# A change to a kernel

A Trainium2 kernel in Tile. Each change is traced through the code before it is run; then its result is given, and at the end why.

## The inputs

From the reference program:

~~~python
kernel_name = 'mk_xattn_ffn_d1_seqx_r4_3b9cda'
~~~

The reference program's inputs, by name, type and shape:

~~~text
x: float32 [8, 256, 512]
ctx_2048: float32 [8, 256, 512]
mask_Bx1x2048_fk1: float32 [8, 1, 512]
L0_xattn_Wq: float32 [256, 256]
L0_xattn_bq: float32 [256]
L0_xattn_Wk: float32 [256, 256]
L0_xattn_bk: float32 [256]
L0_xattn_Wv: float32 [256, 256]
L0_xattn_bv: float32 [256]
L0_ffn_router_w: float32 [8, 512]
L0_ffn_shared_gate: float32 [352, 512]
L0_ffn_shared_up: float32 [352, 512]
L0_ffn_shared_down: float32 [512, 352]
L0_ffn_w_gate: float32 [8, 352, 512]
L0_ffn_w_up: float32 [8, 352, 512]
L0_ffn_w_down: float32 [8, 512, 352]
~~~

## The kernel

This version passes the check below.

~~~python
from collections import deque
from contextlib import ExitStack
import concourse.bass as bass
import concourse.tile as tile
from concourse import mybir
from concourse.masks import make_identity
from concourse._compat import with_exitstack
F32 = mybir.dt.float32
BF16 = mybir.dt.bfloat16
AF = mybir.ActivationFunctionType
ALU = mybir.AluOpType
AX = mybir.AxisListType
PSUM = bass.MemoryType.PSUM
P = 128
B, C, T = 8, 256, 512
HEADS, HD = 16, 16
E, I = 8, 352
NKC = T // P
ICH = [(0, 128), (128, 128), (256, 96)]
BIG = 1.0e6
EPS = 1e-5
NG = 4
NSTEP = 4
@with_exitstack
def xattn_ffn_kernel(
    ctx: ExitStack,
    tc: tile.TileContext,
    x: bass.AP,
    src: bass.AP,
    mask: bass.AP,
    Wq: bass.AP,
    bq: bass.AP,
    Wk: bass.AP,
    bk: bass.AP,
    Wv: bass.AP,
    bv: bass.AP,
    router_w: bass.AP,
    shared_gate: bass.AP,
    shared_up: bass.AP,
    shared_down: bass.AP,
    w_gate: bass.AP,
    w_up: bass.AP,
    w_down: bass.AP,
    out: bass.AP,
):
    nc = tc.nc
    def pool(name, bufs, **kw):
        return ctx.enter_context(tc.tile_pool(name=name, bufs=bufs, **kw))
    const = pool("const", 1)
    wts = pool("wts", 1)
    one = pool("one", 1)
    two = pool("two", 2)
    three = pool("three", 3)
    four = pool("four", 4)
    ps_s = pool("ps_s", 2, space=PSUM)
    ps_av = pool("ps_av", 1, space=PSUM)
    ps_m = pool("ps_m", 3, space=PSUM)
    turn = [0]
    def evacuate(dst, ps):
        turn[0] ^= 1
        if turn[0]:
            nc.vector.tensor_copy(dst, ps)
        else:
            nc.scalar.copy(dst, ps)
    ident = const.tile([P, P], F32, name="ident")
    make_identity(nc, ident)
    negid = const.tile([P, P], F32, name="negid")
    nc.vector.tensor_scalar(negid, ident, -1.0, None, ALU.mult)
    rowis = const.tile([P, 32], F32, name="rowis")
    nc.vector.tensor_reduce(rowis, ident.rearrange("p (j r) -> p r j", j=4), AX.X, ALU.add)
    R16, R17, R18 = (rowis[:, r : r + 1] for r in (16, 17, 18))
    colq = const.tile([P, NG], F32, name="colq")
    colk = const.tile([P, NG], F32, name="colk")
    ck = const.tile([P, 1], F32, name="ck")
    ak = const.tile([P, 1], F32, name="ak")
    cq = const.tile([P, 1], F32, name="cq")
    aq = const.tile([P, 1], F32, name="aq")
    nc.vector.memset(colq, 0.0)
    nc.vector.memset(colk, 0.0)
    for col, bias in ((colq, bq), (colk, bk)):
        by_head = bias.rearrange("(g j d) -> j d g", j=4, d=HD)
        for j in range(4):
            nc.sync.dma_start(out=col[32 * j : 32 * j + HD, :], in_=by_head[j])
    nc.vector.tensor_scalar(cq, R16, -1.0, None, ALU.mult)
    nc.vector.tensor_sub(aq, R16, R17)
    nc.vector.tensor_scalar(aq, aq, BIG, None, ALU.mult)
    nc.vector.tensor_add(ck, R16, R17)
    nc.vector.tensor_add(ck, ck, R18)
    nc.vector.tensor_add(ak, ck, R17)
    nc.vector.tensor_scalar(ak, ak, -1.0, 1.0, ALU.mult, ALU.add)
    nc.vector.tensor_scalar(colq, colq, 0.25, aq, ALU.mult, ALU.add)
    nc.vector.tensor_scalar(colk, colk, ck, None, ALU.add)
    sel = const.tile([P, 4, 32], F32, name="sel")
    pack = const.tile([P, 4, HD], F32, name="pack")
    ident_j = ident.rearrange("p (j r) -> p j r", j=4)
    for odd in range(2):
        r = HD * (1 - odd)
        nc.vector.tensor_copy(sel[:, odd::2, :], ident_j[:, odd::2, r : r + 1].to_broadcast([P, 2, 32]))
        nc.vector.tensor_copy(pack[:, odd::2, :], ident_j[:, odd::2, HD * odd : HD * odd + HD])
    sel = sel.rearrange("p j r -> p (j r)")
    pack = pack.rearrange("p j d -> p (j d)")
    mhalf = const.tile([P, 2], F32, name="mhalf")
    nc.gpsimd.memset(mhalf, -0.5)
    rank = const.tile([P, E], F32, name="rank")
    for e in range(E):
        nc.gpsimd.memset(rank[:, e : e + 1], float(E - e))
    bvb = const.tile([P, C], F32, name="bvb")
    nc.sync.dma_start(out=bvb, in_=bv.partition_broadcast(P))
    NM = []
    for i in range(2):
        nm = const.tile([P, NSTEP, P], F32, name=f"nm{i}")
        nc.gpsimd.memset(nm, 0.0)
        NM.append(nm)
    WqT = wts.tile([P, 2, NG, 4, 32], F32, name="WqT")
    WkT = wts.tile([P, 2, NG, 4, 32], F32, name="WkT")
    WvT = wts.tile([P, 2, C], F32, name="WvT")
    nc.gpsimd.memset(WqT, 0.0)
    nc.gpsimd.memset(WkT, 0.0)
    def load_square(W):
        nat = four.tile([P, 2, C], F32, tag="acc", name="wnat")
        nc.sync.dma_start(out=nat, in_=W.rearrange("(o p) c -> p o c", p=P))
        pt = ps_m.tile([P, 2, 2, P], F32, tag="mm", name="pt")
        for kc in range(2):
            for oh in range(2):
                nc.tensor.transpose(pt[:, kc, oh, :], nat[:, oh, kc * P : (kc + 1) * P], ident)
        return pt.rearrange("p k o c -> p k (o c)")
    pt = load_square(Wq)
    for kc in range(2):
        nc.scalar.mul(
            WqT[:, kc, :, :, 0:HD].rearrange("p g j d -> p (g j) d"),
            pt[:, kc, :].rearrange("p (h d) -> p h d", d=HD),
            0.25,
        )
    pt = load_square(Wk)
    for kc in range(2):
        nc.vector.tensor_copy(
            WkT[:, kc, :, :, 0:HD].rearrange("p g j d -> p (g j) d"),
            pt[:, kc, :].rearrange("p (h d) -> p h d", d=HD),
        )
    pt = load_square(Wv)
    nc.scalar.copy(WvT, pt)
    mnat = one.tile([B * 4, P], F32, name="mnat")
    nc.sync.dma_start(out=mnat, in_=mask.rearrange("b o (c p) -> (b o c) p", p=P))
    mcol = const.tile([P, B * 4], F32, name="mcol")
    pt = ps_m.tile([P, B * 4], F32, tag="mm", name="pt")
    nc.tensor.transpose(pt, mnat, ident[: B * 4, : B * 4])
    nc.vector.tensor_copy(mcol, pt)
    guT = wts.tile([P, E, 2, NKC, I], BF16, name="guT")
    dT = wts.tile([P, E, 3, T], BF16, name="dT")
    sguT = wts.tile([P, 2, NKC, I], F32, name="sguT")
    sdT = wts.tile([P, 3, T], F32, name="sdT")
    rT = wts.tile([P, NKC, E], F32, name="rT")
    def load_router():
        nat = four.tile([E, T], F32, tag="acc", name="wnat")
        nc.sync.dma_start(out=nat, in_=router_w)
        pt = ps_m.tile([P, NKC, E], F32, tag="mm", name="pt")
        for kc in range(NKC):
            nc.tensor.transpose(pt[:, kc, :], nat[:, kc * P : (kc + 1) * P], ident[:E, :E])
        nc.vector.tensor_copy(rT, pt)
    def weight_thunks():
        def up_rows(W, dst, ic):
            i0, n = ICH[ic]
            nat = four.tile([P, T], F32, tag="acc", name="wnat")
            nc.sync.dma_start(out=nat[:n, :], in_=W[i0 : i0 + n, :])
            def go():
                pt = ps_m.tile([P, NKC, P], F32, tag="mm", name="pt")
                for kc in range(NKC):
                    nc.tensor.transpose(pt[:, kc, :n], nat[:n, kc * P : (kc + 1) * P], ident[:n, :n])
                evacuate(dst[:, :, i0 : i0 + n], pt[:, :, :n])
            return go
        def down_rows(W, dst, hc):
            nat = four.tile([P, I], F32, tag="acc", name="wnat")
            nc.sync.dma_start(out=nat, in_=W[hc * P : (hc + 1) * P, :])
            def go():
                pt = ps_m.tile([P, 3, P], F32, tag="mm", name="pt")
                for ic, (i0, n) in enumerate(ICH):
                    nc.tensor.transpose(pt[:n, ic, :], nat[:, i0 : i0 + n], ident)
                cols = slice(hc * P, (hc + 1) * P)
                evacuate(dst[:, 0:2, cols], pt[:, 0:2, :])
                evacuate(dst[: ICH[2][1], 2, cols], pt[: ICH[2][1], 2, :])
            return go
        def of(gate, up, down, gu, d):
            for m, W in ((0, gate), (1, up)):
                for ic in range(3):
                    yield lambda W=W, m=m, ic=ic: up_rows(W, gu[:, m], ic)
            for hc in range(NKC):
                yield lambda hc=hc: down_rows(down, d, hc)
        todo = list(of(shared_gate, shared_up, shared_down, sguT, sdT))
        for e in range(E):
            todo += of(w_gate[e], w_up[e], w_down[e], guT[:, e], dT[:, e])
        ahead = deque()
        def one_more():
            while todo and len(ahead) < 2:
                ahead.append(todo.pop(0)())
            ahead.popleft()()
        return [load_router] + [one_more] * len(todo)
    def norm_stats(rows, n, tag):
        mv = two.tile([P, n, 2], F32, tag=f"mv{tag}", name="mv")
        for i in range(n):
            st = two.tile([P, 6], F32, tag=f"st{tag}", name="st")
            nc.vector.bn_stats(st, rows[i])
            nc.vector.bn_aggr(mv[:, i, :], st)
        ve = two.tile([P, n], F32, tag=f"ve{tag}", name="ve")
        nc.vector.tensor_scalar(ve, mv[:, :, 1], EPS, None, ALU.add)
        rs = two.tile([P, n], F32, tag=f"rs{tag}", name="rs")
        nc.gpsimd.tensor_tensor(rs, ve, mhalf[:, :n], ALU.pow)
        return mv, rs
    S = {}
    def load_batch(b):
        xt = two.tile([P, 2, T], F32, tag="x", name=f"x{b}")
        nc.sync.dma_start(out=xt, in_=x[b].rearrange("(h p) t -> p h t", p=P))
        mb = two.tile([P, T], F32, tag="mb", name=f"mb{b}")
        nc.sync.dma_start(out=mb, in_=mask[b, 0].partition_broadcast(P))
        ct = one.tile([P, 2, T], F32, tag="ctx", name=f"ctx{b}")
        nc.sync.dma_start(out=ct, in_=src[b].rearrange("(h p) t -> p h t", p=P))
        S[b] = {"x": xt, "mb": mb, "ctx": ct}
    def start_batch(b):
        s = S[b]
        xt, mb, ct = s["x"], s["mb"], s["ctx"]
        mbq = one.tile([P, T], F32, tag="mbq", name=f"mbq{b}")
        mbk = one.tile([P, T], F32, tag="mbk", name=f"mbk{b}")
        nc.vector.tensor_scalar(mbq, mb, cq, None, ALU.add)
        nc.vector.tensor_scalar(mbk, mb, ak, ck, ALU.mult, ALU.add)
        mv, rs = norm_stats([xt[:, i, :] for i in range(2)], 2, "a")
        xm = one.tile([P, 2, T], F32, tag="xm", name=f"xm{b}")
        for i in range(2):
            nc.gpsimd.tensor_mul(ct[:, i, :], ct[:, i, :], mb)
            nc.vector.tensor_scalar(
                xm[:, i, :], xt[:, i, :], mv[:, i, 0:1], rs[:, i : i + 1], ALU.subtract, ALU.mult
            )
            nc.gpsimd.tensor_mul(xm[:, i, :], xm[:, i, :], mb)
        s.update(mbq=mbq, mbk=mbk, xm=xm)
    def project_v(b):
        V = two.tile([P, 4, HEADS // 2, 3, HD], F32, tag="V", name=f"V{b}")
        nc.gpsimd.memset(V[:, :, :, 1, :].rearrange("p s h d -> p (s h) d"), 1.0)
        ct = S[b]["ctx"]
        by_pair = lambda t: t.rearrange("p (h o d) -> p o h d", o=2, d=HD)
        for sc in range(4):
            ps = ps_m.tile([P, C], F32, tag="mm", name="psv")
            for kc in range(2):
                nc.tensor.matmul(
                    ps, ct[:, kc, sc * P : (sc + 1) * P], WvT[:, kc, :], start=(kc == 0), stop=(kc == 1)
                )
            for odd in range(2):
                nc.vector.scalar_tensor_tensor(
                    V[:, sc, :, 2 * odd, :],
                    by_pair(bvb)[:, odd], mcol[:, b * 4 + sc : b * 4 + sc + 1], by_pair(ps)[:, odd],
                    ALU.mult, ALU.add,
                )
        S[b]["V"] = V
    QK = {}
    def project_qk(G):
        b, g = divmod(G, NG)
        s = S[b]
        got = []
        for nm, W, rhs, mbx, col in (
            ("q", WqT, s["xm"], s["mbq"], colq),
            ("k", WkT, s["ctx"], s["mbk"], colk),
        ):
            ps = ps_m.tile([P, T], F32, tag="mm", name="ps" + nm)
            for kc in range(2):
                nc.tensor.matmul(
                    ps, W[:, kc, g].rearrange("p j r -> p (j r)"), rhs[:, kc, :], start=(kc == 0), stop=(kc == 1)
                )
            t = three.tile([P, T], F32, tag=nm, name=f"{nm}{G}")
            nc.vector.scalar_tensor_tensor(t, mbx, col[:, g : g + 1], ps, ALU.mult, ALU.add)
            got.append(t)
        QK[G] = tuple(got)
    def row_max(G, tci, half):
        q, k = QK[G]
        ps = ps_s.tile([P, 2, T], F32, tag="s", name="s1")
        for jj in range(2):
            r = slice(32 * (2 * half + jj), 32 * (2 * half + jj) + 32)
            nc.tensor.matmul(ps[:, jj, :], q[r, tci * P : (tci + 1) * P], k[r, :], start=True, stop=True)
        c0 = 64 * half + 18
        nc.vector.reduce_max(NM[G % 2][:, tci, c0 : c0 + 33 : 32], ps, axis=AX.X)
    def take_max(G):
        q, _ = QK[G]
        ps = ps_m.tile([P, T], F32, tag="mm", name="psn")
        for tci in range(NSTEP):
            nc.tensor.matmul(ps[:, tci * P : (tci + 1) * P], NM[G % 2][:, tci, :], negid, start=True, stop=True)
        nc.vector.tensor_add(q, q, ps)
    ET = {}
    def exp_scores(G, sc, half):
        q, k = QK[G]
        if (G, sc) not in ET:
            ET[G, sc] = {}
        ps = ps_s.tile([P, 2, T], F32, tag="s", name="s2")
        for jj in range(2):
            r = slice(32 * (2 * half + jj), 32 * (2 * half + jj) + 32)
            nc.tensor.matmul(ps[:, jj, :], k[r, sc * P : (sc + 1) * P], q[r, :], start=True, stop=True)
        e = three.tile([P, 2, T], F32, tag="e", name="e")
        nc.scalar.activation(e, ps, AF.Exp)
        ET[G, sc][half] = e
    AVT = {}
    def attend(G, sc):
        b, g = divmod(G, NG)
        V = S[b]["V"]
        if sc == 0:
            AVT[G] = ps_av.tile([P, T], F32, tag="av", name="av")
        et = ET.pop((G, sc))
        for j in (2, 3, 0, 1):
            nc.tensor.matmul(
                AVT[G][32 * j : 32 * j + 32, :],
                V[:, sc, 2 * g + j // 2, j % 2 : j % 2 + 2, :].rearrange("p o d -> p (o d)"),
                et[j // 2][:, j % 2, :],
                start=(sc == 0),
                stop=(sc == NSTEP - 1),
            )
    UT = {}
    def divide(G):
        b = G // NG
        u = two.tile([P, T], F32, tag="u", name=f"u{G}")
        nc.scalar.copy(u, AVT.pop(G))
        ps = ps_m.tile([P, T], F32, tag="mm", name="psd")
        nc.tensor.matmul(ps, sel, u, start=True, stop=True)
        rd = one.tile([P, T], F32, tag="rd", name="rd")
        nc.vector.reciprocal(rd, ps)
        nc.gpsimd.tensor_mul(rd, rd, S[b]["mb"])
        nc.gpsimd.tensor_mul(u, u, rd)
        UT[G] = u
    def residual(b, tt):
        s = S[b]
        ps = ps_m.tile([P, T], F32, tag="mm", name="psx")
        for i in range(2):
            nc.tensor.matmul(
                ps[64 * i : 64 * i + 64, :], pack, UT.pop(4 * b + 2 * tt + i), start=True, stop=True
            )
        acc = four.tile([P, T], F32, tag="acc", name=f"acc{b}_{tt}")
        nc.vector.tensor_add(acc, s["x"][:, tt, :], ps)
        mv, rs = norm_stats([acc], 1, "f")
        xn = one.tile([P, T], F32, tag="xn", name="xn")
        nc.vector.tensor_scalar(xn, acc, mv[:, 0, 0:1], rs[:, 0:1], ALU.subtract, ALU.mult)
        nc.gpsimd.tensor_add(acc, acc, xn)
        s["acc", tt] = acc
        s["xn", tt] = xn
    def turn_tokens(b, tt):
        s = S[b]
        xn = s.pop(("xn", tt))
        if tt == 0:
            s["xT"] = two.tile([P, NKC, C], F32, tag="xT", name=f"xT{b}")
            s["xTb"] = two.tile([P, NKC, C], BF16, tag="xTb", name=f"xTb{b}")
        ps = ps_m.tile([P, NKC, P], F32, tag="mm", name="pst")
        for kc in range(NKC):
            nc.tensor.transpose(ps[:, kc, :], xn[:, kc * P : (kc + 1) * P], ident)
        cols = slice(tt * P, (tt + 1) * P)
        nc.scalar.copy(s["xT"][:, :, cols], ps)
        nc.gpsimd.tensor_copy(s["xTb"][:, :, cols], s["xT"][:, :, cols])
    def route(b):
        xT = S[b]["xT"]
        sm = lambda nm, n=E: two.tile([P, 2, n], F32, tag="r_" + nm, name=nm)
        wide = lambda t: t.to_broadcast([P, 2, E])
        ps = ps_m.tile([P, 2, E], F32, tag="mm", name="psr")
        for tt in range(2):
            for kc in range(NKC):
                nc.tensor.matmul(
                    ps[:, tt, :], xT[:, kc, tt * P : (tt + 1) * P], rT[:, kc, :],
                    start=(kc == 0), stop=(kc == NKC - 1),
                )
        w = sm("w")
        nc.vector.tensor_copy(w, ps)
        m = sm("m", 1)
        nc.vector.reduce_max(m[:, :, 0], w, axis=AX.X)
        nc.vector.tensor_sub(w, w, wide(m))
        nc.scalar.activation(w, w, AF.Exp)
        nc.vector.reduce_sum(m[:, :, 0], w, axis=AX.X)
        nc.vector.reciprocal(m, m)
        nc.vector.tensor_mul(w, w, wide(m))
        left = w
        hits = []
        rank2 = rank.rearrange("p (o e) -> p o e", o=1).to_broadcast([P, 2, E])
        for i in range(2):
            best = sm("best", 1)
            hit = sm(f"hit{i}")
            nc.vector.reduce_max(best[:, :, 0], left, axis=AX.X)
            nc.vector.tensor_tensor(hit, left, wide(best), ALU.is_equal)
            nc.vector.tensor_mul(hit, hit, rank2)
            first = sm("first", 1)
            nc.vector.reduce_max(first[:, :, 0], hit, axis=AX.X)
            nc.vector.tensor_tensor(hit, hit, wide(first), ALU.is_equal)
            hits.append(hit)
            if i == 0:
                left = sm("left")
                nc.vector.scalar_tensor_tensor(left, hit, -2.0, w, ALU.mult, ALU.add)
        nc.vector.tensor_add(hits[0], hits[0], hits[1])
        comb16 = two.tile([P, 2, E], BF16, tag="r_comb16", name="comb16")
        nc.vector.tensor_mul(comb16, w, hits[0])
        comb = sm("comb")
        nc.vector.tensor_scalar(comb, comb16, 0.5, None, ALU.mult)
        S[b]["comb"] = comb
    def gate_up(b, gu, xT, dt, tag):
        h = two.tile([P, 3, C], dt, tag="h" + tag, name="h", bufs=1 if dt == F32 else 2)
        def product(ps, m, ic):
            i0, n = ICH[ic]
            for kc in range(NKC):
                nc.tensor.matmul(
                    ps, gu[:, m, kc, i0 : i0 + n], xT[:, kc, :], start=(kc == 0), stop=(kc == NKC - 1)
                )
        pg = ps_m.tile([P, 2, C], F32, tag="mm", name="pg")
        pu = ps_m.tile([P, 2, C], F32, tag="mm", name="pu")
        for m, ps in ((0, pg), (1, pu)):
            for ic in range(2):
                product(ps[:, ic, :], m, ic)
        th = two.tile([P, 2, C], F32, tag="th", name="th")
        nc.scalar.activation(th, pg, AF.Tanh, scale=0.5)
        nc.vector.scalar_tensor_tensor(h[:, 0:2, :], th, 1.0, pu, ALU.add, ALU.mult)
        n = ICH[2][1]
        pgu = ps_m.tile([P, 2, C], F32, tag="mm", name="pgu")
        for m in range(2):
            product(pgu[:n, m, :], m, 2)
        th = two.tile([P, C], F32, tag="th", name="th")
        nc.scalar.activation(th[:n, :], pgu[:n, 0, :], AF.Tanh, scale=0.5)
        nc.vector.scalar_tensor_tensor(h[:n, 2, :], th[:n, :], 1.0, pgu[:n, 1, :], ALU.add, ALU.mult)
        return h
    def down(b, h, d, e):
        s = S[b]
        for tt in range(2):
            ps = ps_m.tile([P, T], F32, tag="mm", name="psy")
            for ic, (i0, n) in enumerate(ICH):
                nc.tensor.matmul(
                    ps, h[:n, ic, tt * P : (tt + 1) * P], d[:n, ic, :], start=(ic == 0), stop=(ic == 2)
                )
            acc = s["acc", tt]
            scale = 0.5 if e is None else s["comb"][:, tt, e : e + 1]
            nc.vector.scalar_tensor_tensor(acc, ps, scale, acc, ALU.mult, ALU.add)
    def ffn_thunks(b):
        hs = {}
        def gu_of(e):
            s = S[b]
            if e is None:
                hs[e] = gate_up(b, sguT, s["xT"], F32, "s")
            else:
                hs[e] = gate_up(b, guT[:, e], s["xTb"], BF16, "")
        def down_of(e):
            down(b, hs.pop(e), sdT if e is None else dT[:, e], e)
        def store():
            for tt in range(2):
                nc.sync.dma_start(out=out[b, tt * P : (tt + 1) * P, :], in_=S[b]["acc", tt])
            del S[b]
        units = [None] + list(range(E))
        todo = [lambda: gu_of(None), lambda: route(b)]
        for before, e in zip(units, units[1:]):
            todo += [lambda e=e: gu_of(e), lambda e=before: down_of(e)]
        return todo + [lambda: down_of(units[-1]), store]
    last = B * NG
    queue = deque()
    def fill(steps):
        n = -(-len(queue) // max(steps, 1))
        for _ in range(n):
            queue.popleft()()
    load_batch(0)
    start_batch(0)
    project_qk(0)
    project_qk(1)
    project_v(0)
    for st in range(NSTEP):
        for half in range(2):
            row_max(0, st, half)
    take_max(0)
    queue.extend(weight_thunks())
    steps_left = NG * NSTEP
    for G in range(last + 1):
        b, g = divmod(G, NG)
        for st in range(NSTEP):
            if G < last:
                for half in range(2):
                    if G + 1 < last:
                        row_max(G + 1, st, half)
                    exp_scores(G, st, 1 - half)
            if st > 0 and G < last:
                attend(G, st - 1)
            if G > 0:
                pb, pg = divmod(G - 1, NG)
                if st == 0:
                    attend(G - 1, NSTEP - 1)
                    divide(G - 1)
                elif st == 1 and pg % 2 == 1:
                    residual(pb, pg // 2)
                elif st == 2 and pg % 2 == 1:
                    turn_tokens(pb, pg // 2)
                elif st == 3 and pg == 3:
                    assert not queue
                    queue.extend(ffn_thunks(pb))
                    steps_left = NG * NSTEP
            if G < last:
                if g == 1 and st == 0 and b + 1 < B:
                    load_batch(b + 1)
                if g == 2 and st == 0 and b + 1 < B:
                    start_batch(b + 1)
                if g == 3 and st == 1 and b + 1 < B:
                    project_v(b + 1)
                if st == 2 and G + 2 < last:
                    project_qk(G + 2)
                if st == 3 and G + 1 < last:
                    take_max(G + 1)
            fill(steps_left)
            steps_left -= 1
    while queue:
        queue.popleft()()
_INS = [
    "x", "ctx_2048", "mask_Bx1x2048_fk1",
    "L0_xattn_Wq", "L0_xattn_bq", "L0_xattn_Wk", "L0_xattn_bk", "L0_xattn_Wv", "L0_xattn_bv",
    "L0_ffn_router_w", "L0_ffn_shared_gate", "L0_ffn_shared_up", "L0_ffn_shared_down",
    "L0_ffn_w_gate", "L0_ffn_w_up", "L0_ffn_w_down",
]
_OUTS = [((B, C, T), "float32")]
def kernel(**inputs):
    import numpy as _np
    import concourse.bacc as _bacc
    import concourse.tile as _tile
    from concourse import mybir as _mybir
    from concourse.bass_utils import run_bass_kernel_spmd as _run
    nc = _bacc.Bacc("TRN2", target_bir_lowering=False, num_devices=1)
    arrays, args = {}, []
    for name in _INS:
        a = _np.ascontiguousarray(inputs[name])
        arrays[f"in_{name}_dram"] = a
        args.append(nc.dram_tensor(f"in_{name}_dram", a.shape, _mybir.dt.from_np(a.dtype), kind="ExternalInput").ap())
    for i, (shape, dtype) in enumerate(_OUTS):
        dt = _mybir.dt.from_np(_np.dtype(dtype))
        args.append(nc.dram_tensor(f"out_{i}_dram", shape, dt, kind="ExternalOutput").ap())
    with _tile.TileContext(nc) as tc:
        xattn_ffn_kernel(tc, *args)
    r = _run(nc, [arrays], core_ids=[0])
    got = tuple(r.results[0][f"out_{i}_dram"] for i in range(len(_OUTS)))
    return got[0]
~~~

## The check

Each version is built for the chip and then run in the instruction-level simulator with its race detector on. The run must end, and the outputs must be finite and agree with the reference within bounds. A version can fail by a data race, a semaphore race, a deadlock, NaN or inf, wrong values, a read of memory that it has not written, or a refusal by the build. The simulator fills memory that was never written with NaN and refuses most reads of bytes that still belong to an earlier tile. Tile gives a tile its slot at its first write; tiles of one tag take their slots in the order in which the code first writes them, while other ready work may be reordered; a deadlock over slots is found when the kernel is built.

## Change 1, to the kernel above

~~~diff
--- before.py
+++ after.py
@@ -44,6 +44,7 @@
     out: bass.AP,
 ):
     nc = tc.nc
+    ctx.enter_context(tc.manual_schedule())
     def pool(name, bufs, **kw):
         return ctx.enter_context(tc.tile_pool(name=name, bufs=bufs, **kw))
     const = pool("const", 1)
@@ -51,7 +52,7 @@
     one = pool("one", 1)
     two = pool("two", 2)
     three = pool("three", 3)
-    four = pool("four", 4)
+    seven = pool("seven", 7)
     ps_s = pool("ps_s", 2, space=PSUM)
     ps_av = pool("ps_av", 1, space=PSUM)
     ps_m = pool("ps_m", 3, space=PSUM)
@@ -117,7 +118,7 @@
     nc.gpsimd.memset(WqT, 0.0)
     nc.gpsimd.memset(WkT, 0.0)
     def load_square(W):
-        nat = four.tile([P, 2, C], F32, tag="acc", name="wnat")
+        nat = seven.tile([P, 2, C], F32, tag="acc", name="wnat")
         nc.sync.dma_start(out=nat, in_=W.rearrange("(o p) c -> p o c", p=P))
         pt = ps_m.tile([P, 2, 2, P], F32, tag="mm", name="pt")
         for kc in range(2):
@@ -151,7 +152,7 @@
     sdT = wts.tile([P, 3, T], F32, name="sdT")
     rT = wts.tile([P, NKC, E], F32, name="rT")
     def load_router():
-        nat = four.tile([E, T], F32, tag="acc", name="wnat")
+        nat = seven.tile([E, T], F32, tag="acc", name="wnat")
         nc.sync.dma_start(out=nat, in_=router_w)
         pt = ps_m.tile([P, NKC, E], F32, tag="mm", name="pt")
         for kc in range(NKC):
@@ -160,7 +161,7 @@
     def weight_thunks():
         def up_rows(W, dst, ic):
             i0, n = ICH[ic]
-            nat = four.tile([P, T], F32, tag="acc", name="wnat")
+            nat = seven.tile([P, T], F32, tag="acc", name="wnat")
             nc.sync.dma_start(out=nat[:n, :], in_=W[i0 : i0 + n, :])
             def go():
                 pt = ps_m.tile([P, NKC, P], F32, tag="mm", name="pt")
@@ -169,7 +170,7 @@
                 evacuate(dst[:, :, i0 : i0 + n], pt[:, :, :n])
             return go
         def down_rows(W, dst, hc):
-            nat = four.tile([P, I], F32, tag="acc", name="wnat")
+            nat = seven.tile([P, I], F32, tag="acc", name="wnat")
             nc.sync.dma_start(out=nat, in_=W[hc * P : (hc + 1) * P, :])
             def go():
                 pt = ps_m.tile([P, 3, P], F32, tag="mm", name="pt")
@@ -185,15 +186,18 @@
                     yield lambda W=W, m=m, ic=ic: up_rows(W, gu[:, m], ic)
             for hc in range(NKC):
                 yield lambda hc=hc: down_rows(down, d, hc)
-        todo = list(of(shared_gate, shared_up, shared_down, sguT, sdT))
-        for e in range(E):
-            todo += of(w_gate[e], w_up[e], w_down[e], guT[:, e], dT[:, e])
+        todo = []
+        for ex in [None] + list(range(E)):
+            if ex is None:
+                todo += of(shared_gate, shared_up, shared_down, sguT, sdT)
+            else:
+                todo += of(w_gate[ex], w_up[ex], w_down[ex], guT[:, ex], dT[:, ex])
         ahead = deque()
         def one_more():
-            while todo and len(ahead) < 2:
+            while todo and len(ahead) < 3:
                 ahead.append(todo.pop(0)())
             ahead.popleft()()
-        return [load_router] + [one_more] * len(todo)
+        return [(0.5, one_more)] * len(todo)
     def norm_stats(rows, n, tag):
         mv = two.tile([P, n, 2], F32, tag=f"mv{tag}", name="mv")
         for i in range(n):
@@ -230,12 +234,15 @@
             )
             nc.gpsimd.tensor_mul(xm[:, i, :], xm[:, i, :], mb)
         s.update(mbq=mbq, mbk=mbk, xm=xm)
-    def project_v(b):
-        V = two.tile([P, 4, HEADS // 2, 3, HD], F32, tag="V", name=f"V{b}")
-        nc.gpsimd.memset(V[:, :, :, 1, :].rearrange("p s h d -> p (s h) d"), 1.0)
+    def project_v(b, only=None):
+        if only in (None, 0):
+            V = two.tile([P, 4, HEADS // 2, 3, HD], F32, tag="V", name=f"V{b}")
+            nc.gpsimd.memset(V[:, :, :, 1, :].rearrange("p s h d -> p (s h) d"), 1.0)
+            S[b]["V"] = V
+        V = S[b]["V"]
         ct = S[b]["ctx"]
         by_pair = lambda t: t.rearrange("p (h o d) -> p o h d", o=2, d=HD)
-        for sc in range(4):
+        for sc in range(4) if only is None else [only]:
             ps = ps_m.tile([P, C], F32, tag="mm", name="psv")
             for kc in range(2):
                 nc.tensor.matmul(
@@ -247,16 +254,17 @@
                     by_pair(bvb)[:, odd], mcol[:, b * 4 + sc : b * 4 + sc + 1], by_pair(ps)[:, odd],
                     ALU.mult, ALU.add,
                 )
-        S[b]["V"] = V
     QK = {}
-    def project_qk(G):
+    def project_qk(G, side=None):
         b, g = divmod(G, NG)
         s = S[b]
-        got = []
-        for nm, W, rhs, mbx, col in (
+        got = QK.setdefault(G, [])
+        for i, (nm, W, rhs, mbx, col) in enumerate((
             ("q", WqT, s["xm"], s["mbq"], colq),
             ("k", WkT, s["ctx"], s["mbk"], colk),
-        ):
+        )):
+            if side not in (None, i):
+                continue
             ps = ps_m.tile([P, T], F32, tag="mm", name="ps" + nm)
             for kc in range(2):
                 nc.tensor.matmul(
@@ -265,7 +273,6 @@
             t = three.tile([P, T], F32, tag=nm, name=f"{nm}{G}")
             nc.vector.scalar_tensor_tensor(t, mbx, col[:, g : g + 1], ps, ALU.mult, ALU.add)
             got.append(t)
-        QK[G] = tuple(got)
     def row_max(G, tci, half):
         q, k = QK[G]
         ps = ps_s.tile([P, 2, T], F32, tag="s", name="s1")
@@ -308,17 +315,19 @@
                 stop=(sc == NSTEP - 1),
             )
     UT = {}
+    def divide_copy(G):
+        u = two.tile([P, T], F32, tag="u", name=f"u{G}")
+        nc.scalar.copy(u, AVT.pop(G))
+        UT[G] = u
     def divide(G):
         b = G // NG
-        u = two.tile([P, T], F32, tag="u", name=f"u{G}")
-        nc.scalar.copy(u, AVT.pop(G))
+        u = UT[G]
         ps = ps_m.tile([P, T], F32, tag="mm", name="psd")
         nc.tensor.matmul(ps, sel, u, start=True, stop=True)
         rd = one.tile([P, T], F32, tag="rd", name="rd")
         nc.vector.reciprocal(rd, ps)
         nc.gpsimd.tensor_mul(rd, rd, S[b]["mb"])
         nc.gpsimd.tensor_mul(u, u, rd)
-        UT[G] = u
     def residual(b, tt):
         s = S[b]
         ps = ps_m.tile([P, T], F32, tag="mm", name="psx")
@@ -326,10 +335,10 @@
             nc.tensor.matmul(
                 ps[64 * i : 64 * i + 64, :], pack, UT.pop(4 * b + 2 * tt + i), start=True, stop=True
             )
-        acc = four.tile([P, T], F32, tag="acc", name=f"acc{b}_{tt}")
+        acc = seven.tile([P, T], F32, tag="acc", name=f"acc{b}_{tt}")
         nc.vector.tensor_add(acc, s["x"][:, tt, :], ps)
         mv, rs = norm_stats([acc], 1, "f")
-        xn = one.tile([P, T], F32, tag="xn", name="xn")
+        xn = one.tile([P, T], F32, tag="rd", name="xn")
         nc.vector.tensor_scalar(xn, acc, mv[:, 0, 0:1], rs[:, 0:1], ALU.subtract, ALU.mult)
         nc.gpsimd.tensor_add(acc, acc, xn)
         s["acc", tt] = acc
@@ -388,115 +397,172 @@
         comb = sm("comb")
         nc.vector.tensor_scalar(comb, comb16, 0.5, None, ALU.mult)
         S[b]["comb"] = comb
-    def gate_up(b, gu, xT, dt, tag):
-        h = two.tile([P, 3, C], dt, tag="h" + tag, name="h", bufs=1 if dt == F32 else 2)
+    def gate_up(get, gu, dt, tag, hs, e):
+        t = {}
+        unit = 0.44 if dt == BF16 else 1.72
         def product(ps, m, ic):
             i0, n = ICH[ic]
+            xT = get()
             for kc in range(NKC):
                 nc.tensor.matmul(
                     ps, gu[:, m, kc, i0 : i0 + n], xT[:, kc, :], start=(kc == 0), stop=(kc == NKC - 1)
                 )
-        pg = ps_m.tile([P, 2, C], F32, tag="mm", name="pg")
-        pu = ps_m.tile([P, 2, C], F32, tag="mm", name="pu")
-        for m, ps in ((0, pg), (1, pu)):
-            for ic in range(2):
-                product(ps[:, ic, :], m, ic)
-        th = two.tile([P, 2, C], F32, tag="th", name="th")
-        nc.scalar.activation(th, pg, AF.Tanh, scale=0.5)
-        nc.vector.scalar_tensor_tensor(h[:, 0:2, :], th, 1.0, pu, ALU.add, ALU.mult)
+        def whole(m):
+            t[m] = ps_m.tile([P, 2, C], F32, tag="mm", name="pg" if m == 0 else "pu")
+        def gate():
+            th = two.tile([P, 2, C], F32, tag="th", name="th")
+            nc.scalar.activation(th, t[0], AF.Tanh, scale=0.5)
+            t["th"] = th
+        def first():
+            hs[e] = two.tile([P, 3, C], dt, tag="h" + tag, name="h", bufs=1 if dt == F32 else 2)
+            nc.vector.scalar_tensor_tensor(hs[e][:, 0:2, :], t["th"], 1.0, t[1], ALU.add, ALU.mult)
         n = ICH[2][1]
-        pgu = ps_m.tile([P, 2, C], F32, tag="mm", name="pgu")
-        for m in range(2):
-            product(pgu[:n, m, :], m, 2)
-        th = two.tile([P, C], F32, tag="th", name="th")
-        nc.scalar.activation(th[:n, :], pgu[:n, 0, :], AF.Tanh, scale=0.5)
-        nc.vector.scalar_tensor_tensor(h[:n, 2, :], th[:n, :], 1.0, pgu[:n, 1, :], ALU.add, ALU.mult)
-        return h
-    def down(b, h, d, e):
+        def rest(m):
+            if m == 0:
+                t["gu"] = ps_m.tile([P, 2, C], F32, tag="mm", name="pgu")
+            product(t["gu"][:n, m, :], m, 2)
+        def last():
+            th = two.tile([P, C], F32, tag="th", name="th")
+            nc.scalar.activation(th[:n, :], t["gu"][:n, 0, :], AF.Tanh, scale=0.5)
+            nc.vector.scalar_tensor_tensor(hs[e][:n, 2, :], th[:n, :], 1.0, t["gu"][:n, 1, :], ALU.add, ALU.mult)
+        def part(m, ic, *more):
+            def go():
+                if ic == 0:
+                    whole(m)
+                product(t[m][:, ic, :], m, ic)
+                for f in more:
+                    f()
+            return unit, go
+        return [
+            part(0, 0), part(0, 1, gate), part(1, 0), part(1, 1, first),
+            (unit, lambda: rest(0)), (unit, lambda: (rest(1), last())),
+        ]
+    def down(b, h, d, e, tt):
         s = S[b]
-        for tt in range(2):
-            ps = ps_m.tile([P, T], F32, tag="mm", name="psy")
-            for ic, (i0, n) in enumerate(ICH):
-                nc.tensor.matmul(
-                    ps, h[:n, ic, tt * P : (tt + 1) * P], d[:n, ic, :], start=(ic == 0), stop=(ic == 2)
-                )
-            acc = s["acc", tt]
-            scale = 0.5 if e is None else s["comb"][:, tt, e : e + 1]
-            nc.vector.scalar_tensor_tensor(acc, ps, scale, acc, ALU.mult, ALU.add)
-    def ffn_thunks(b):
+        ps = ps_m.tile([P, T], F32, tag="mm", name="psy")
+        for ic, (i0, n) in enumerate(ICH):
+            nc.tensor.matmul(
+                ps, h[:n, ic, tt * P : (tt + 1) * P], d[:n, ic, :], start=(ic == 0), stop=(ic == 2)
+            )
+        acc = s["acc", tt]
+        scale = 0.5 if e is None else s["comb"][:, tt, e : e + 1]
+        nc.vector.scalar_tensor_tensor(acc, ps, scale, acc, ALU.mult, ALU.add)
+    def ffn_units(b):
         hs = {}
         def gu_of(e):
-            s = S[b]
             if e is None:
-                hs[e] = gate_up(b, sguT, s["xT"], F32, "s")
-            else:
-                hs[e] = gate_up(b, guT[:, e], s["xTb"], BF16, "")
+                return gate_up(lambda: S[b]["xT"], sguT, F32, "s", hs, e)
+            return gate_up(lambda: S[b]["xTb"], guT[:, e], BF16, "", hs, e)
         def down_of(e):
-            down(b, hs.pop(e), sdT if e is None else dT[:, e], e)
-        def store():
-            for tt in range(2):
-                nc.sync.dma_start(out=out[b, tt * P : (tt + 1) * P, :], in_=S[b]["acc", tt])
-            del S[b]
+            d = sdT if e is None else dT[:, e]
+            cost = 2.6 if e is None else 0.66
+            return [(cost, lambda tt=tt: down(b, hs[e], d, e, tt)) for tt in range(2)]
+        def store(tt):
+            nc.sync.dma_start(out=out[b, tt * P : (tt + 1) * P, :], in_=S[b]["acc", tt])
         units = [None] + list(range(E))
-        todo = [lambda: gu_of(None), lambda: route(b)]
+        todo = [gu_of(None) + [(1.6, lambda: route(b))]]
         for before, e in zip(units, units[1:]):
-            todo += [lambda e=e: gu_of(e), lambda e=before: down_of(e)]
-        return todo + [lambda: down_of(units[-1]), store]
+            todo.append(gu_of(e) + down_of(before))
+        last = down_of(units[-1])
+        todo[-1] += [
+            (last[tt][0], lambda tt=tt: (last[tt][1](), store(tt))) for tt in range(2)
+        ]
+        return todo
     last = B * NG
+    LEAD = 2
     queue = deque()
-    def fill(steps):
-        n = -(-len(queue) // max(steps, 1))
-        for _ in range(n):
-            queue.popleft()()
+    done = [0.0, 0.0]
+    def spend(us):
+        done[0] += us
+    def fill(until):
+        while queue and done[0] < until:
+            us, go = queue.popleft()
+            go()
+            done[0] += us
     load_batch(0)
     start_batch(0)
     project_qk(0)
     project_qk(1)
     project_v(0)
-    for st in range(NSTEP):
-        for half in range(2):
-            row_max(0, st, half)
+    load_router()
+    for r in range(8):
+        row_max(0, r // 2, r % 2)
     take_max(0)
-    queue.extend(weight_thunks())
-    steps_left = NG * NSTEP
-    for G in range(last + 1):
-        b, g = divmod(G, NG)
-        for st in range(NSTEP):
-            if G < last:
-                for half in range(2):
-                    if G + 1 < last:
-                        row_max(G + 1, st, half)
-                    exp_scores(G, st, 1 - half)
-            if st > 0 and G < last:
-                attend(G, st - 1)
-            if G > 0:
-                pb, pg = divmod(G - 1, NG)
-                if st == 0:
-                    attend(G - 1, NSTEP - 1)
-                    divide(G - 1)
-                elif st == 1 and pg % 2 == 1:
-                    residual(pb, pg // 2)
-                elif st == 2 and pg % 2 == 1:
-                    turn_tokens(pb, pg // 2)
-                elif st == 3 and pg == 3:
-                    assert not queue
-                    queue.extend(ffn_thunks(pb))
-                    steps_left = NG * NSTEP
-            if G < last:
-                if g == 1 and st == 0 and b + 1 < B:
+    for r in range(LEAD):
+        row_max(1, r // 2, r % 2)
+    weights = weight_thunks()
+    PER = len(weights) // (E + 1)
+    EARLY = 5
+    FIXED = 8 * (1.0 + 0.45) + 0.9 + 1.8 + 0.9 + 0.45 + 0.5 + 2 * 0.9
+    for b in range(B):
+        if b == 0:
+            queue.extend(weights[: EARLY * PER])
+        else:
+            units = ffn_units(b - 1)
+            if b == 1:
+                for i in range(EARLY, E + 1):
+                    at = i - 3
+                    units[at] = units[at] + weights[i * PER : (i + 1) * PER]
+            for u in units:
+                queue.extend(u)
+        held = list(queue)
+        total = sum(us for us, _ in held) + NG * FIXED
+        if b > 0:
+            queue.clear()
+        done[0] = 0.0
+        for g in range(NG):
+            G = NG * b + g
+            for h in range(8):
+                n = 8 * g + h
+                st, half = divmod(h, 2)
+                R = 8 * (G + 1) + h + LEAD
+                if R // 8 < last:
+                    row_max(R // 8, (R % 8) // 2, R % 2)
+                exp_scores(G, st, 1 - half)
+                spend(1.0)
+                if h == 6 - LEAD + 1 and G + 1 < last:
+                    take_max(G + 1)
+                    spend(0.9)
+                if half == 0 and st > 0:
+                    attend(G, st - 1)
+                    spend(0.9)
+                if G > 0:
+                    pb, pg = divmod(G - 1, NG)
+                    if h == 0:
+                        attend(G - 1, NSTEP - 1)
+                        divide_copy(G - 1)
+                        spend(0.9)
+                    elif h == 1:
+                        divide(G - 1)
+                        spend(0.9)
+                    elif h == 4 and pg % 2 == 1:
+                        residual(pb, pg // 2)
+                        spend(1.8)
+                    elif h == 6 and pg % 2 == 1:
+                        turn_tokens(pb, pg // 2)
+                        spend(0.5)
+                        if pg == 3:
+                            queue.extend(held)
+                if g == 0 and h == 4 and b + 1 < B:
                     load_batch(b + 1)
-                if g == 2 and st == 0 and b + 1 < B:
+                if g == 2 and h == 0 and b + 1 < B:
                     start_batch(b + 1)
-                if g == 3 and st == 1 and b + 1 < B:
-                    project_v(b + 1)
-                if st == 2 and G + 2 < last:
-                    project_qk(G + 2)
-                if st == 3 and G + 1 < last:
-                    take_max(G + 1)
-            fill(steps_left)
-            steps_left -= 1
-    while queue:
-        queue.popleft()()
+                if g == 2 and h in (2, 3, 5, 7) and b + 1 < B:
+                    project_v(b + 1, (2, 3, 5, 7).index(h))
+                    spend(0.45)
+                if h in (2, 3) and G + 2 < last:
+                    project_qk(G + 2, h - 2)
+                    spend(1.8)
+                fill(total * (n + 1) / (8 * NG))
+        fill(1e9)
+    attend(last - 1, NSTEP - 1)
+    divide_copy(last - 1)
+    divide(last - 1)
+    residual(B - 1, 1)
+    turn_tokens(B - 1, 1)
+    for u in ffn_units(B - 1):
+        for _, go in u:
+            go()
 _INS = [
     "x", "ctx_2048", "mask_Bx1x2048_fk1",
     "L0_xattn_Wq", "L0_xattn_bq", "L0_xattn_Wk", "L0_xattn_bk", "L0_xattn_Wv", "L0_xattn_bv",
~~~

### Trace

1. The diff, hunk by hunk:
- `ctx.enter_context(tc.manual_schedule())` is entered before any pool.
- Pool `four` (4) becomes `seven` (7); tag `acc` holds `wnat` and `acc`, 2048 B per slot.
- `weight_thunks`: three natural tiles ahead instead of two; costs are attached; the router is loaded separately.
- `project_v(b, only)` and `project_qk(G, side)` are split; `QK[G]` is a list.
- `divide` is split into `divide_copy` and `divide`; tag `u`.
- `xn` moves to tag `rd` (one slot).
- `gate_up` and `down` become small units; tags `mm`, `th`, `h`, `hs`.
- Main loop: half-steps `h` 0..7, `LEAD = 2`, `load_batch(b + 1)` at `g == 0 and h == 4`, `start_batch` at g 2 h 0, `project_v` at g 2 h 2, 3, 5, 7, and `fill` by cost.

2. Space. SBUF grows by 3 x 2048 less 2048 for `xn`, so it is added up in bytes.
- const about 7424.
- wts: 4096 + 4096 + 2048 + 45056 + 24576 + 11264 + 6144 + 128 = 97408.
- one: 512 + 4096 + 2048 + 2048 + 4096 + 2048 = 14848.
- two: x 8192, mb 4096, V 12288, u 4096, xT 8192, xTb 4096, hs 3072, h 3072, th 4096, small tiles about 1400: about 52600.
- three: 6144 + 6144 + 12288 = 24576.
- seven: 14336.

The total is about 211200 against about 208 KiB (the Trainium skill's SBUF page gives about 208 KiB usable). It fits narrowly. PSUM is 2x2 + 1 + 3 = 8 banks, unchanged.

3. Row maxima. Do they run on projected q and k, before `take_max` alters q? The prologue does row_max(0, all), take_max(0), and row_max(1) items 0 and 1. At G=0 h=0, R = 8 + 0 + 2 = 10, item 2 of G=1. At h=5, R = 15, the last item, then `take_max(1)` because h == 6 - 2 + 1. At h=6, R = 16, row_max(2, 0, 0), whose q came at h=2 and k at h=3. It writes NM[0], last read by take_max(0). The last trips are cut off by `R // 8 < last`. This closes.

4. Tag `e`, three slots. At h=2 `exp_scores` takes the third while two from st 0 are alive; `attend(G, 0)` then frees two. At h=0 of the next G the count is again two plus one. Tag `av`: the copy at h=0 precedes `attend(G, 0)` at h=2. Tag `u`: two live, popped by `residual` at h=4. Tags `q` and `k`: G, G+1 and G+2 make three, and G-1 was last read at h=7 of the previous G. All close in code order.

5. Tag `rd`. `rd` lives inside `divide` at h=1. `xn` is written at h=4 and last read in `turn_tokens` at h=6, with no `divide` between. Closed.

6. Tag `mm`, three slots. Between units at most one is held: `t[0]` from part(0,0) to `gate`, then `t[1]`, then `t["gu"]`. Each other user allocates and drains at once. Tag `h`: gu(e) comes before down(e-1), two live. Closed.

7. Tag `acc` in block 1: acc(0,0), acc(0,1), acc(1,0) and three natural tiles make 6 of 7. Weights: i=5 (expert 4) goes into units[2], and expert 4's gate_up is in units[5]; i=8 goes into units[5] and is used in units[8]. Closed.

8. `load_batch(b + 1)` at G=4b, h=4. Tag `x`, two slots: x(b-1) is last read by `residual(b-1, 1)` in the same half-step, coded before the load. Tag `mb`: mb(b-1) is last read by `divide(4b-1)` at h=1. Both close.
Tag `ctx` comes from `one`, a single slot: `ct = one.tile([P, 2, T], F32, tag="ctx", ...)`. Who reads ctx(b) after G=4b h=4? `("k", WkT, s["ctx"], ...)` in `project_qk(G + 2, h - 2)`. At G=4b+1 h=3 it projects G+2 = 4b+3, still batch b. So ctx(b+1)'s first write stands in the code before ctx(b)'s last read, by seven half-steps.

9. Is that harmless as it was before? The passing version loads at g 1 st 0 and also reads ctx(b) at g 1 st 2, but there other ready work may be reordered past the waiting DMA. The change adds `manual_schedule()`, whose name says code order is kept; its body is not printed. Taken as kept order, two readings exist.
- One global order: the ctx(1) DMA needs a slot whose release depends on a matmul coded later, so nothing advances.
- Order per engine: the ctx(1) DMA waits at the head of the sync queue for TensorE's k matmul of G=3. Everything behind it on that queue waits too.

10. Does TensorE reach that matmul under the per-engine reading? The budget for b=0 is 50 x 0.5 + 4 x 17.95 = 96.8, about 3.03 per half-step. After n=3, `spend` is 4 x 1.0 + 0.9 + 3.6 = 8.5 against 12.1, so 8 thunks have run and 10 natural tiles have been fetched. From n=4 to n=10 the target reaches 33.3 while `spend` reaches about 22.7, so about 21 thunks have run.
Thunk 11 onwards transposes tiles whose `nc.sync.dma_start(out=nat[:n, :], ...)` is coded after the ctx(1) DMA. Those transposes are ahead of the k matmul (n=11) in TensorE's order. TensorE therefore waits for natural tile 11, tile 11 waits behind ctx(1) on sync, and ctx(1) waits for TensorE's matmul at n=11. The cycle closes on either reading.

11. Other single-slot tags at a batch change: `mbq`, `mbk` and `xm` are rewritten by `start_batch` at g 2 h 0, after their last reads at g 1 h 2 (`xm`, `mbq`) and g 1 h 3 (`mbk`). V(b+1) at g 2 replaces V(b-1), last read at g 0 h 0. Only `ctx` is out of order.

12. Weighing. Values, banks and space close. The one fault is the `ctx` slot, requested at G=0 h=4 and released only by a read at G=1 h=3 under a fixed order. It is met in the first batch, when slots are assigned at build. The remaining doubt is whether `manual_schedule` really forbids reordering. Forecast: a deadlock over the `ctx` slot.

Verdict before the run: it deadlocks (chance of passing: 12 in 100).

### Result

The version deadlocked.

~~~text
DeadlockException: Deadlock detected!
Tile ctx1_451 (needed by I-452, InstDMACopy from kernel.py::219) is waiting for a slot of tag 'ctx' of pool 'one' (bufs=1); all of that tag's slots are held by ctx0_187.
If the tiles on a line above must be live at the same time, raise bufs= for their tag or give some of them another tag.
  line 588, in kernel: with _tile.TileContext(nc) as tc:
~~~

## Trying a fix

Step 8 found this: `ctx1_451`, written by `I-452`, needs the single `ctx` slot of pool `one` that `ctx0_187` holds until the k projection at g 1 h 3. The load has to follow that read and precede `start_batch`; a second slot's 4096 B exceed step 2's room.

~~~diff
--- before.py
+++ after.py
@@ -544,5 +544,5 @@
                         if pg == 3:
                             queue.extend(held)
-                if g == 0 and h == 4 and b + 1 < B:
+                if g == 1 and h == 4 and b + 1 < B:
                     load_batch(b + 1)
                 if g == 2 and h == 0 and b + 1 < B:
~~~

At g 1 h 4 the q and k projections of the batch's last group stand earlier in the code, so every read of the old context precedes the new load, and `start_batch` follows at g 2 h 0. Tags `x` and `mb` only gain slack. No tile or byte is added. The narrow margin of about 1600 B and a hidden slot or ordering fault under the fixed schedule remain as risks, but the counts of the other tags close. Chance of passing: 87 in 100.

The patched version passed the check.

The run confirms that loading after the k projection cures the fault for the check and exposes no other there; the patched version was not run on a chip. Given up is part of the earlier prefetch: the load now leads `start_batch` by four half-steps instead of twelve. `xt` and `mb` move with it, though step 8 closed their tags; a split of `load_batch` that delays only `ct` was not tried.

## Why change 1 failed

A slot of a single-slot tag can be released only after the old tile's last read, so under kept code order the new tile's first write must stand behind that read wherever, as in step 10, the read waits for work that stands behind the write. The rule comes from the code and the message. The kernel before the change also loads early, at `g == 1 and st == 0`, before `project_qk(3)` at st 2; what likely protected it is a scheduler that lets other ready work pass a waiting DMA.

On a chip. The build stops while the instructions are being ordered, so no program exists and nothing reaches a chip.

The trace in hindsight. Step 8 decided it, finding the last ctx(b) read seven half-steps after the load. Step 10 miscounts. "8 thunks have run and 10 natural tiles have been fetched" is false: `fill` runs 5 + 4 + 0 + 0, giving 9 thunks and 11 tiles. "Thunk 11 onwards" is false: the first transposed tile fetched after the ctx1 DMA is tile 12, in thunk 12, so "TensorE therefore waits for natural tile 11, tile 11 waits behind ctx(1) on sync" is false too: the tile is 12. "about 21 thunks have run" is false: 23 by n=10. The cycle survives these corrections. Step 9 rested on the unprinted body of `manual_schedule()`; the failing run and the pass of the patched version agree with kept code order, but do not choose between its two readings. The byte total of step 2 recounts correctly.

To carry over. When a change fixes the schedule to code order, or moves a prefetch under such a schedule, check for each tag that a new tile's first write stands after the last use of the tile whose slot it needs, including reads made by projections running two groups ahead. With one slot that is the tile just before it.
